# Routing section of the second FFN layer: transpose raw rows and fold the layer norm into the logits, with split aggregation and filler matmuls on the tensor engine

A Trainium2 kernel in raw Bass, reviewed for correctness before it was run.

## The reference

~~~python
import numpy as np
import jax
import jax.numpy as jnp
def _softmax(x, axis=-1):
    return jax.nn.softmax(x, axis=axis)
def _gelu(x):
    return jax.nn.gelu(x, approximate=True)
def _silu(x):
    return jax.nn.silu(x)
def _sigmoid(x):
    return jax.nn.sigmoid(x)
def _layernorm(x, axis=-1, eps=1e-05):
    m = jnp.mean(x, axis=axis, keepdims=True)
    v = jnp.var(x, axis=axis, keepdims=True)
    return (x - m) / jnp.sqrt(v + eps)
def _scatter_add(tgt, idx, src, axis=0):
    return tgt.at[idx].add(src)
def _segment_sum(src, seg, n):
    return jax.ops.segment_sum(src, seg, n)
kernel_name = 'mk_gnn_ffn_d2_gnn_r8_f6a076'
def setup_inputs(seed: int=0):
    np.random.seed(seed)
    _w = jnp.asarray
    def _rec_inputs():
        import jax
        import jax.numpy as jnp
        _gk = jax.random.key(seed)
        x = -0.0002117 + 1 * jax.random.normal(jax.random.fold_in(_gk, 1), (1250, 512), jnp.float32)
        src = jax.random.randint(jax.random.fold_in(_gk, 2), (40000,), 0, 1250, jnp.int32)
        dst = jnp.minimum((1250 * jax.random.uniform(jax.random.fold_in(_gk, 3), (40000,)) ** 2.0).astype(jnp.int32), 9999)
        _o = jnp.argsort(dst, stable=True)
        src = src[_o]
        dst = dst[_o]
        return (x, src, dst)
    x, src, dst = _rec_inputs()
    def _L0_gnn_setup():
        import jax, jax.numpy as jnp
        import numpy as np
        N, E, H, D_IN, D_PRIME = (6250, 100000, 8, 512, 64)
        def _segment_softmax(scores, seg, num_segments):
            smax = jax.ops.segment_max(scores, seg, num_segments=num_segments)
            ex = jnp.exp(scores - smax[seg])
            denom = jax.ops.segment_sum(ex, seg, num_segments=num_segments)
            return ex / denom[seg]
        key = jax.random.key(seed)
        ks = jax.random.split(key, 6)
        x = jax.random.normal(ks[0], (N, D_IN), dtype=jnp.float32)
        edge_index = jax.random.randint(ks[1], (2, E), 0, N)
        Ws = jax.random.normal(ks[2], (H, D_IN, D_PRIME), dtype=jnp.float32) * 0.05
        Wb = jax.random.normal(ks[3], (H, D_PRIME), dtype=jnp.float32) * 0.05
        a_w = jax.random.normal(ks[4], (H, 2 * D_PRIME), dtype=jnp.float32) * 0.05
        a_b = jax.random.normal(ks[5], (H,), dtype=jnp.float32) * 0.05
        return dict(x=x, edge_index=edge_index, Ws=Ws, Wb=Wb, a_w=a_w, a_b=a_b)
    _L0_gnn_all = _L0_gnn_setup()
    _L0_gnn_in = {k: v for k, v in _L0_gnn_all.items() if k in ('Ws', 'Wb', 'a_w', 'a_b')}
    del _L0_gnn_all
    def _L0_ffn_setup():
        import jax, jax.numpy as jnp
        import numpy as np
        B, S, D, E, O = (1024, 256, 512, 16, 512)
        key = jax.random.key(seed)
        k_x, k_wg, k_bg, k_we, k_be = jax.random.split(key, 5)
        scale_g = 1.0 / np.sqrt(D)
        scale_e = 1.0 / np.sqrt(D)
        return {'x': jax.random.normal(k_x, (B, S, D), dtype=jnp.float32), 'Wg': jax.random.uniform(k_wg, (D, E), jnp.float32, -scale_g, scale_g), 'bg': jax.random.uniform(k_bg, (E,), jnp.float32, -scale_g, scale_g), 'We': jax.random.uniform(k_we, (E, D, O), jnp.float32, -scale_e, scale_e), 'be': jax.random.uniform(k_be, (E, O), jnp.float32, -scale_e, scale_e)}
    _L0_ffn_all = _L0_ffn_setup()
    _L0_ffn_in = {k: v for k, v in _L0_ffn_all.items() if k in ('Wg', 'bg', 'We', 'be')}
    del _L0_ffn_all
    def _L1_gnn_setup():
        import jax, jax.numpy as jnp
        import numpy as np
        N_NODES = 6250
        N_EDGES = 50000
        IN_DIM = 512
        OUT_DIM = 512
        key = jax.random.key(seed)
        k1, k2, k3, k4 = jax.random.split(key, 4)
        x = jax.random.normal(k1, (N_NODES, IN_DIM), dtype=jnp.float32)
        edge_index = jax.random.randint(k2, (2, N_EDGES), 0, N_NODES, dtype=jnp.int64)
        W = jax.random.normal(k3, (OUT_DIM, IN_DIM), dtype=jnp.float32) / np.sqrt(IN_DIM)
        b = jax.random.normal(k4, (OUT_DIM,), dtype=jnp.float32) * 0.01
        return {'x': x, 'edge_index': edge_index, 'W': W, 'b': b}
    _L1_gnn_all = _L1_gnn_setup()
    _L1_gnn_in = {k: v for k, v in _L1_gnn_all.items() if k in ('W', 'b')}
    del _L1_gnn_all
    def _L1_ffn_setup():
        import jax, jax.numpy as jnp
        import numpy as np
        B, S, H, E, F = (4, 256, 512, 8, 512)
        key = jax.random.key(seed)
        k = jax.random.split(key, 7)
        x = jax.random.normal(k[0], (B, S, H), dtype=jnp.float32)
        Wr = jax.random.normal(k[1], (H, E), dtype=jnp.float32) / np.sqrt(H)
        br = jnp.zeros((E,), dtype=jnp.float32)
        W1 = jax.random.normal(k[2], (E, H, F), dtype=jnp.float32) / np.sqrt(H)
        b1 = jnp.zeros((E, F), dtype=jnp.float32)
        W2 = jax.random.normal(k[3], (E, F, H), dtype=jnp.float32) / np.sqrt(F)
        b2 = jnp.zeros((E, H), dtype=jnp.float32)
        return {'x': x, 'Wr': Wr, 'br': br, 'W1': W1, 'b1': b1, 'W2': W2, 'b2': b2}
    _L1_ffn_all = _L1_ffn_setup()
    _L1_ffn_in = {k: v for k, v in _L1_ffn_all.items() if k in ('Wr', 'br', 'W1', 'b1', 'W2', 'b2')}
    del _L1_ffn_all
    return {'x': x, 'src': src, 'dst': dst, 'L0_gnn_Ws': _L0_gnn_in['Ws'], 'L0_gnn_Wb': _L0_gnn_in['Wb'], 'L0_gnn_a_w': _L0_gnn_in['a_w'], 'L0_gnn_a_b': _L0_gnn_in['a_b'], 'L0_ffn_Wg': _L0_ffn_in['Wg'], 'L0_ffn_bg': _L0_ffn_in['bg'], 'L0_ffn_We': _L0_ffn_in['We'], 'L0_ffn_be': _L0_ffn_in['be'], 'L1_gnn_W': _L1_gnn_in['W'], 'L1_gnn_b': _L1_gnn_in['b'], 'L1_ffn_Wr': _L1_ffn_in['Wr'], 'L1_ffn_br': _L1_ffn_in['br'], 'L1_ffn_W1': _L1_ffn_in['W1'], 'L1_ffn_b1': _L1_ffn_in['b1'], 'L1_ffn_W2': _L1_ffn_in['W2'], 'L1_ffn_b2': _L1_ffn_in['b2']}
def reference(x, src, dst, L0_gnn_Ws, L0_gnn_Wb, L0_gnn_a_w, L0_gnn_a_b, L0_ffn_Wg, L0_ffn_bg, L0_ffn_We, L0_ffn_be, L1_gnn_W, L1_gnn_b, L1_ffn_Wr, L1_ffn_br, L1_ffn_W1, L1_ffn_b1, L1_ffn_W2, L1_ffn_b2):
    import jax
    import jax.numpy as jnp
    def _L0_gnn_ref(x, edge_index, Ws, Wb, a_w, a_b):
        import jax, jax.numpy as jnp
        import numpy as np
        N, E, H, D_IN, D_PRIME = (6250, 100000, 8, 512, 64)
        def _segment_softmax(scores, seg, num_segments):
            smax = jax.ops.segment_max(scores, seg, num_segments=num_segments)
            ex = jnp.exp(scores - smax[seg])
            denom = jax.ops.segment_sum(ex, seg, num_segments=num_segments)
            return ex / denom[seg]
        v_src, v_tgt = (edge_index[0], edge_index[1])
        n = x.shape[0]
        outs = []
        for h in range(Ws.shape[0]):
            Wx = x @ Ws[h] + Wb[h]
            d = Wx.shape[-1]
            s = Wx[v_tgt] @ a_w[h, :d] + Wx[v_src] @ a_w[h, d:] + a_b[h]
            s = jax.nn.leaky_relu(s, negative_slope=0.2)
            alpha = _segment_softmax(s, v_tgt, n)
            outs.append(jax.ops.segment_sum(alpha[:, None] * Wx[v_src], v_tgt, num_segments=n))
        return jnp.stack(outs, axis=1).reshape(n, -1)
    def _L0_ffn_ref(x, Wg, bg, We, be):
        import jax, jax.numpy as jnp
        import numpy as np
        B, S, D, E, O = (1024, 256, 512, 16, 512)
        scores = jax.nn.softmax(jnp.mean(x, axis=1) @ Wg + bg, axis=-1)
        idx = jnp.argmax(scores, axis=-1)
        gate = jnp.take_along_axis(scores, idx[:, None], axis=-1)
        W_sel = We[idx]
        b_sel = be[idx]
        y = jnp.einsum('bsd,bdo->bso', x, W_sel) + b_sel[:, None, :]
        return gate[:, :, None] * y
    def _L1_gnn_ref(x, edge_index, W, b):
        import jax, jax.numpy as jnp
        import numpy as np
        N_NODES = 6250
        N_EDGES = 50000
        IN_DIM = 512
        OUT_DIM = 512
        n = x.shape[0]
        loops = jnp.arange(n, dtype=edge_index.dtype)
        row = jnp.concatenate([edge_index[0], loops])
        col = jnp.concatenate([edge_index[1], loops])
        deg = jax.ops.segment_sum(jnp.ones(row.shape[0], dtype=x.dtype), row, num_segments=n)
        dis = jax.lax.rsqrt(deg)
        norm = dis[row] * dis[col]
        h = x @ W.T + b
        out = jax.ops.segment_sum(norm[:, None] * h[row], col, num_segments=n)
        return jax.nn.relu(out)
    def _L1_ffn_ref(x, Wr, br, W1, b1, W2, b2):
        import jax, jax.numpy as jnp
        import numpy as np
        B, S, H, E, F = (4, 256, 512, 8, 512)
        b, s, h = x.shape
        xt = x.reshape(-1, h)
        logits = xt @ Wr + br
        probs = jax.nn.softmax(logits, axis=-1)
        G = jnp.max(probs, axis=-1)
        idx = jnp.argmax(probs, axis=-1)
        h1 = jax.nn.relu(jnp.einsum('nh,ehf->nef', xt, W1) + b1)
        eo = jnp.einsum('nef,efh->neh', h1, W2) + b2
        Eout = jnp.take_along_axis(eo, idx[:, None, None], axis=1)[:, 0, :]
        y = G[:, None] * Eout
        return y.reshape(b, s, h)
    edge_index = jnp.stack([src, dst])
    x = x + _L0_gnn_ref(_layernorm(x, axis=-1), edge_index, L0_gnn_Ws, L0_gnn_Wb, L0_gnn_a_w, L0_gnn_a_b)
    x = x + _L0_ffn_ref(_layernorm(x, axis=-1)[None], L0_ffn_Wg, L0_ffn_bg, L0_ffn_We, L0_ffn_be)[0]
    x = x + _L1_gnn_ref(_layernorm(x, axis=-1), edge_index, L1_gnn_W, L1_gnn_b)
    x = x + _L1_ffn_ref(_layernorm(x, axis=-1)[None], L1_ffn_Wr, L1_ffn_br, L1_ffn_W1, L1_ffn_b1, L1_ffn_W2, L1_ffn_b2)[0]
    return x
_drawn_inputs = setup_inputs
def setup_inputs(seed=0):
    import zlib
    import numpy as np
    out = dict(_drawn_inputs(seed))
    spreads = {'L1_ffn_br': (0.0, 0.1), 'L1_ffn_b1': (0.0, 0.311), 'L1_ffn_b2': (0.0, 0.1)}
    factors = {'L0_gnn_a_b': 4.349, 'L0_ffn_be': 6.353, 'L1_gnn_b': 2.976}
    for name, (base, spread) in spreads.items():
        noise = np.random.default_rng([zlib.crc32(name.encode()), seed]).standard_normal(out[name].shape)
        drawn = base * np.exp(spread * noise) if base else spread * noise
        out[name] = jnp.asarray(drawn.astype(out[name].dtype))
    for name, factor in factors.items():
        out[name] = (out[name] * factor).astype(out[name].dtype)
    return out
~~~

## The kernel before

This version passed the check below.

Parts that the change does not touch are left out, as marked.

~~~python
import math
import numpy as np
import concourse.bass as bass
from concourse import mybir
from contextlib import ExitStack
F32 = mybir.dt.float32
F16 = mybir.dt.float16
I32 = mybir.dt.int32
ALU = mybir.AluOpType
ACT = mybir.ActivationFunctionType
AX = mybir.AxisListType
P = 128
NODES, D = 1250, 512
T = (NODES + P - 1) // P
NP = T * P
LAST = NODES - (T - 1) * P
K = D // P
EDGES = 40000
CH = 3
GE = CH * P
NG = (EDGES + GE - 1) // GE
GLAST = EDGES - (NG - 1) * GE
WN = 16
NW = NP // WN
RW = WN * T
NPAIR = NG + NW - 1
LB = 8
LC = LB * CH
NB = NPAIR // LB
MAXPASS = (NG * NW + NPAIR - 1) // NPAIR
H, F = 8, 64
FE = F + 1
E0, E1 = 16, 8
S1 = 208
SPILL = E1 * S1
NO = (NODES - S1 + P - 1) // P
ROW = D + 3 + E1
FAR = 4096
WS = 256.0
RZ = 4
WARM = 16
FILL = 24
BY_ACT = (0, 1, 3, 4, 5, 6, 8, 9)
AT_VALUE, AT_WEIGH, AT_NUMER, AT_LOW = 2, 5, 6, 7
STEEP = 1e30
RX = 4
RW32 = 6
BEGIN = {1 + t: t for t in range(T)}
B_GW = max(BEGIN) + 2
B_CS = B_GW + K
EPS = 1e-5
SLOPE = 0.2
def gnn_ffn_kernel(nc, x_d, src_d, dst_d, Ws_d, Wb_d, aw_d, ab_d, Wg_d, bg_d, We_d, be_d, gW_d, gb_d,
                   Wr_d, br_d, W1_d, b1_d, W2_d, b2_d, out_d):
    ctx = ExitStack()
    with ctx:
        def sb(name, shape, dt=F32):
            return ctx.enter_context(nc.sbuf_tensor(name, shape, dt))
        sems = {}
        def sem(name):
            if name not in sems:
                sems[name] = ctx.enter_context(nc.semaphore(name))
            return sems[name]
        def carve(region, at, shape, dt=F32):
            n = int(np.prod(shape))
            words = n if dt in (F32, I32) else (n + 1) // 2
            v = region[:, at:at + words]
            if dt != F32:
# ... lines 69 to 72 left out
            return v, at + words
        row = sb("row", [P, T, ROW])
        x = row[:, :, 0:D]
        ident = sb("ident", [P, P])
        ident16 = sb("ident16", [P, P], F16)
        tri = sb("tri", [P, P])
        ones = sb("ones", [P, P])
        zero16 = sb("zero16", [P, 400], F16)
        xh_ring = sb("xh_ring", [P, 2, D])
        xT_ring = sb("xT_ring", [P, 2, K, P])
        xTs = xT_ring[:, :, :, :].rearrange("p a k m -> p (a k m)").bitcast(F16).rearrange("p (a c k m) -> p a c k m", a=2, c=2, k=K)
        gb_bc = sb("gb_bc", [P, D])
        be_bc = sb("be_bc", [P, D])
# ... lines 86 to 163 left out
        hT16, o = carve(work, o, [2, 2, K, S1], F16)
        h32 = xT_ring[:, :, :, :].rearrange("p a k m -> p (a k m)")[:, 0:4 * S1].rearrange("p (a b m) -> p a b m", a=2, b=2)
        b2_ring = [gb_bc, be_bc]
        W0T, _ = carve(work, 0, [2, D])
        thrT, _ = carve(work, 0, [NP])
        hs, o = carve(work, 0, [2, D])
        rtmp, o = carve(work, o, [2, D])
        sum_junk = hs[:, 0, :].rearrange("p (k m) -> p k m", k=K)
        gW, _ = carve(work, 1812, [K, D])
# ... lines 173 to 189 left out
        A12, at = carve(small, at, [2, T, H])
        B12, at = carve(small, at, [2, T, H])
        A2 = A12[:, 1, :, :]
        steep, at = carve(small, at, [T, H])
        grp, at = carve(small, at, [8])
        kt, at = carve(small, at, [MAXPASS])
        npass, at = carve(small, at, [1], I32)
        rden, at = carve(small, at, [H])
        msum, at = carve(small, at, [T, K])
        mean, at = carve(small, at, [K])
        gt, at = carve(small, at, [4, E0])
        gs, at = carve(small, at, [8])
        gidx, at = carve(small, at, [1], I32)
        at = 0
        lg, at = carve(small, at, [T, E1])
        mx10, at = carve(small, at, [T])
        em, at = carve(small, at, [T])
        oh, at = carve(small, at, [T, E1])
        osum, at = carve(small, at, [T, E1])
        eq, at = carve(small, at, [T, E1])
        rank, at = carve(small, at, [T])
        first, at = carve(small, at, [T])
        over, at = carve(small, at, [T])
        pos, at = carve(small, at, [T], I32)
        cmp_, at = carve(small, at, [E1, NO])
        tl, at = carve(small, at, [E1])
        cum, at = carve(small, at, [E1])
        base, at = carve(small, at, [E1])
        tcmp, at = carve(small, at, [NO, E1 - 1])
        te_f, at = carve(small, at, [NO])
        te, at = carve(small, at, [NO], I32)
        nspill, at = carve(small, at, [1], I32)
        b1o, at = carve(small, at, [K])
        gsum, at = carve(small, at, [RX, 2])
        gate, at = carve(small, at, [RX, 2])
        gate_ws, at = carve(small, at, [RX, 2])
        iotaM = sb("iotaM", [P, NO])
        iotaJ = sb("iotaJ", [P, NO])
        valid = sb("valid", [P, 1])
        bank = [ctx.enter_context(nc.psum_tensor(f"bank{i}", [P, 512], F32)) for i in range(8)]
        thr_d = nc.dram_tensor("thr_scratch", [H, NP], F32, kind="Internal").ap()
        xp_d = nc.dram_tensor("xperm_scratch", [SPILL + NO * P, ROW], F32, kind="Internal").ap()
        def table_banks(j):
            return (bank[2], bank[3]) if j < 2 else (bank[6], bank[7])
        block = ctx.enter_context(nc.Block())
        def at_least(eng, name, value):
            if isinstance(value, int) and value <= 0:
                return
            eng.wait_ge(sem(name), value)
        def bc(ap, shape):
            return ap.unsqueeze(len(ap.shape)).to_broadcast(shape)
        def targets(engine, off):
            _, at = nc.values_load_multi_w_load_instructions(
                wk[0:1, bass.ds(off, LB)], engines=[engine], min_val=0, max_val=NP - WN,
# ... lines 244 to 250 left out
        def _(sp):
# ... lines 252 to 305 left out
            for e in range(RX):
                load_tokens(e)
            sp.wait_ge(sem("agg_done"), T)
            for e in range(3, RW32):
                load_weights(e)
# ... lines 311 to 337 left out
        def _(g):
# ... lines 339 to 342 left out
            nc.gpsimd.memset(a_blk, 0.0).then_inc(sem("a_zeroed"), 1)
            nc.gpsimd.memset(ones[:, :], 1.0).then_inc(sem("pc"), 1)
            nc.gpsimd.memset(ident[:, :], 0.0).then_inc(sem("pc"), 1)
            g.wait_ge(sem("pc"), 2)
# ... lines 347 to 398 left out
            for t in range(T + 3):
                if t < T:
                    g.wait_ge(sem("relu_made"), t + 1)
                    nc.gpsimd.tensor_tensor(x[:, t, :], x[:, t, :], rtmp[:, t % 2, :], ALU.add).then_inc(sem("x4_made"), 1)
                if t >= 3:
                    scatter(t - 3)
# ... lines 405 to 426 left out
        def _(a):
            act = nc.scalar.activation
            def ln_sqrt(n):
                a.wait_ge(sem("ln_var"), n + 1)
                act(sd[:, n % 2:n % 2 + 1], ve[:, n % 2:n % 2 + 1], ACT.Sqrt).then_inc(sem("ln_sd"), 1)
            def ln_copy(n, b, dst, made="xT_hi"):
                a.wait_ge(sem("xt_psum"), n + 1)
                act(dst, b[:, :].rearrange("p (k m) -> p k m", k=K), ACT.Copy).then_inc(sem(made), 1)
            def ln_norm(n, xt, dst):
                a.wait_ge(sem("ln_rs"), n - T + 1)
                a.wait_ge(sem("xt_psum"), n - 1)
                act(dst, xt, ACT.Identity, bias=nm[:, n % 2:n % 2 + 1], scale=rs[:, n % 2:n % 2 + 1]).then_inc(sem("xh_made"), 1)
            def token_sum(t):
                a.wait_ge(sem("xt_psum"), T + t + 1)
                a.wait_ge(sem("xT_hi"), T + t)
                for k in range(K):
# ... lines 443 to 482 left out
            a.wait_ge(sem("ld_w0"), 16 * (K + 2))
            act(W016[:, 0, :, :], W0.rearrange("p k h f -> p k (h f)"), ACT.Copy, scale=WS).then_inc(sem("weight_hi"), 1)
            a.wait_ge(sem("tables"), 1)
            at = [targets(mybir.EngineType.Activation, 0)]
            for b in range(NB):
# ... lines 488 to 500 left out
                if b - B_GW in range(K):
                    k = b - B_GW
                    a.wait_ge(sem("gwT_psum"), k + 1)
                    act(gWT[:, 0, k, :], bank[6 + k % 2][:, :], ACT.Copy, scale=WS).then_inc(sem("weight_hi"), 1)
                if b == B_CS:
                    for i, n in enumerate((4, 4, 2)):
# ... lines 507 to 536 left out
            def mask(h, m):
# ... lines 538 to 541 left out
                s = BY_ACT[m]
                act(zmask[i % 2], thr_bc[:, h % 2, :], ACT.Sigmoid, bias=steep[:, s, h:h + 1], scale=-STEEP).then_inc(sem("z_made"), 1)
            a.wait_ge(sem("hist_done"), 1)
            hi(0)
# ... lines 546 to 560 left out
            for t in range(T):
                ln_sqrt(T + t)
                ln_norm(T + t, x[:, t, :], xh_ring[:, t % 2, :])
                if 4 + t < T:
                    degree(4 + t)
                if t < T - 1:
                    token_sum(t)
                else:
                    a.wait_ge(sem("mean_ready"), 1)
                ln_copy(T + t, bank[4 + t % 2], x2T[:, t, 0, :, :])
                if t == T - 3:
                    a.wait_ge(sem("dis"), 1)
                    act(dis[:, :], deg[:, :], ACT.Sqrt).then_inc(sem("dis"), 1)
            act(gs[0:1, 6:7], ones[0:1, 0:1], ACT.Exp)
            a.wait_ge(sem("gate"), 2)
            act(gt[0:1, 1, :], gt[0:1, 0, :], ACT.Exp, bias=gs[0:1, 1:2], accum_out=gs[0:1, 2:3]).then_inc(sem("gate"), 1)
            act(gs[0:1, 7:8], ones[0:1, 0:1], ACT.Sqrt)
            for k in range(K):
                a.wait_ge(sem(f"ld_we{k}"), 16)
                act(We[:, 0, k, :], We32[:, k, :], ACT.Copy, scale=WS).then_inc(sem("weight_hi"), 1)
            for t in range(T + 2):
                if t < T:
                    ln_sqrt(2 * T + t)
                    ln_norm(2 * T + t, x[:, t, :], xh_ring[:, t % 2, :])
                    if t >= 2:
                        a.wait_ge(sem("linC"), t - 1)
                    ln_copy(2 * T + t, bank[t % 2], xTs[:, t % 2, 0, :, :])
                if t >= 2:
                    a.wait_ge(sem("hs_made"), t - 1)
                    act(hp[:, t - 2, 0, :], hs[:, t % 2, :], ACT.Copy).then_inc(sem("h_hi"), 1)
            def w_hi(e, l):
                a.wait_ge(sem(f"ld_w32_{e % RW32}"), 32 * (e // RW32 + 1))
                if e >= 2:
                    a.wait_ge(sem(("m1_done", "m2_done")[l]), 2 * (e - 1))
                w = W32[e % RW32][:, l, :, :]
                if l:
                    act(w, w, ACT.Copy, scale=WS).then_inc(sem("w_scaled"), 1)
                    a.wait_ge(sem("w_scaled"), e + 1)
                act(W16[e % 2][l][:, 0, :, :], w, ACT.Copy, scale=1.0 if l else WS).then_inc(sem(f"w_hi{l}"), 1)
            w_hi(0, 1)
            w_hi(0, 0)
            for t in range(T + 1):
                if t < T:
                    a.wait_ge(sem("agg_done"), t + 1)
                    if t >= 2:
                        a.wait_ge(sem("x4_made"), t - 1)
                    act(rtmp[:, t % 2, :], bank[6 + t % 2][:, :], ACT.Relu, scale=dis[:, t:t + 1]).then_inc(sem("relu_made"), 1)
                    ln_sqrt(3 * T + t)
                if t >= 1:
                    if t >= 3:
                        a.wait_ge(sem("linD"), t - 2)
                    ln_copy(3 * T + t - 1, bank[(t - 1) % 2], xT_ring[:, (t - 1) % 2, :, :], "xT_ready")
            a.wait_ge(sem("agg_done"), T)
            w_hi(1, 1)
            w_hi(1, 0)
            a.wait_ge(sem("b1_psum"), 1)
            act(b1T[:, :, :].rearrange("p e k -> p (e k)"), bank[7][:, 0:E1 * K], ACT.Copy).then_inc(sem("b1_made"), 1)
            a.wait_ge(sem("b1_made"), 1)
            def gates(e):
                r = e % RX
                a.wait_ge(sem(f"ld_xs{r}"), 16 * (e // RX + 1))
                for j in range(2):
                    lg_x = xs[:, r, j, D + 3:ROW]
                    act(lg_x, lg_x, ACT.Exp, accum_out=gsum[:, r, j:j + 1]).then_inc(sem("gates_summed"), 1)
            def x_hi(e):
                if e >= 2:
                    a.wait_ge(sem("m1_done"), 2 * (e - 1))
# ... lines 628 to 631 left out
            def hidden(e):
                for q in range(2):
# ... lines 634 to 637 left out
                    for b in range(2):
                        f = 2 * q + b
                        act(h32[:, q, b, :], bank[2 + q][:, b * S1:(b + 1) * S1], ACT.Relu,
                            bias=b1T[:, e, f:f + 1], scale=1.0 / WS).then_inc(sem("h32_made"), 1)
            x_hi(0)
            gates(0)
# ... lines 644 to 657 left out
            with a.If(n > 0):
                with a.Fori(0, n) as i:
# ... lines 660 to 663 left out
                    a.sem_inc(sem("act_step"), 1)
                    act(xT_ring[:, 0, :, :], bank[0][:, :].rearrange("p (k m) -> p k m", k=K), ACT.Copy).then_inc(sem("o_xT"), 1)
                    a.wait_ge(sem("o_m1"), i + 1)
                    a.sem_inc(sem("act_step"), 1)
                    for f in range(K):
                        act(xT_ring[:, 1, f, :], bank[2][:, f * P:(f + 1) * P], ACT.Relu, bias=b1o[:, f:f + 1]).then_inc(sem("o_hT"), 1)
        @block.vector
        def _(v):
            V = nc.vector
# ... lines 673 to 677 left out
            def ln_stats(n, xt, keep=None):
# ... lines 679 to 682 left out
                V.tensor_scalar(ve[:, i:i + 1], m[:, 1:2], EPS, None, ALU.add).then_inc(sem("ln_var"), 1)
            def ln_norm(n, xt, dst, keep=None):
                i = n % 2
                m, r = (mv[:, i, 0:1], rs[:, i:i + 1]) if keep is None else (keep[:, 0:1], keep[:, 1:2])
                v.wait_ge(sem("ln_sd"), n + 1)
                link(V.reciprocal(r, sd[:, i:i + 1]))
                if n >= 2:
                    v.wait_ge(sem("xt_psum"), n - 1)
                V.tensor_scalar(dst, xt, m, r, ALU.subtract, ALU.mult).then_inc(sem("xh_made"), 1)
            def ln_scale(n):
                i = n % 2
                v.wait_ge(sem("ln_sd"), n + 1)
                link(V.reciprocal(rs[:, i:i + 1], sd[:, i:i + 1]))
                V.scalar_tensor_tensor(nm[:, i:i + 1], mv[:, i, 0:1], -1.0, rs[:, i:i + 1], ALU.mult, ALU.mult).then_inc(sem("ln_rs"), 1)
            def xT_low(n, b, xt16):
                v.wait_ge(sem("xT_hi"), n + 1)
                V.tensor_tensor(xt16[:, 1, :, :], b[:, :].rearrange("p (k m) -> p k m", k=K), xt16[:, 0, :, :],
                                ALU.subtract).then_inc(sem("xT_ready"), 1)
            V.memset(zero16[:, :], 0.0).then_inc(sem("zero16_set"), 1)
            V.memset(C2, 0.0).then_inc(sem("C_zeroed"), 1)
            v.wait_ge(sem("ld_edges"), 64)
# ... lines 704 to 863 left out
            for t in range(T):
# ... lines 865 to 872 left out
                link(V.tensor_scalar(rden[:, :], num[:, :, F], 1e-30, None, ALU.max))
                link(V.reciprocal(rden[:, :], rden[:, :]))
                link(V.tensor_tensor(num[:, :, 0:F], num[:, :, 0:F], bc(rden, [P, H, F]), ALU.mult))
                xt = x[:, t, :]
# ... lines 877 to 883 left out
                if t == T - 3:
                    v.wait_ge(sem("deg_made"), T)
                    V.tensor_scalar(deg[:, :], deg[:, :], 1.0, None, ALU.add).then_inc(sem("dis"), 1)
                if t == T - 1:
                    v.wait_ge(sem("dis"), 2)
                    V.reciprocal(dis[:, :], dis[:, :]).then_inc(sem("dis"), 1)
            t = T - 1
            v.wait_ge(sem("xt_psum"), T + t + 1)
            V.tensor_reduce(msum[:, t, :], bank[4 + t % 2][:, :].rearrange("p (k m) -> p k m", k=K), AX.X, ALU.add).then_inc(sem("mean_ready"), 1)
            v.wait_ge(sem("mean_ready"), 1)
            v.wait_ge(sem("xT_hi"), 2 * T - 1)
            V.tensor_reduce(mean, msum.rearrange("p t k -> p k t"), AX.X, ALU.add).then_inc(sem("mean_ready"), 1)
            v.wait_ge(sem("xT_hi"), 2 * T)
            xT_low(T + t, bank[4 + t % 2], x2T[:, t, :, :, :])
            v.wait_ge(sem("ld_w1"), 96)
            v.wait_ge(sem("gate"), 1)
            link(V.scalar_tensor_tensor(gt[0:1, 0, :], bank[2][0:1, 0:E0], 1.0 / NODES, bg[:, :], ALU.mult, ALU.add))
            link(V.tensor_reduce(gs[0:1, 0:1], gt[0:1, 0, :], AX.X, ALU.max))
            V.tensor_scalar(gs[0:1, 1:2], gs[0:1, 0:1], -1.0, None, ALU.mult).then_inc(sem("gate"), 1)
            link(V.scalar_tensor_tensor(gt[0:1, 2, :], gt[0:1, 0, :], gs[0:1, 0:1], iota16[0:1, :], ALU.is_ge, ALU.mult))
            link(V.tensor_reduce(gs[0:1, 3:4], gt[0:1, 2, :], AX.X, ALU.min))
            V.tensor_scalar(gidx[0:1, :], gs[0:1, 3:4], 99.0, None, ALU.add).then_inc(sem("gate_idx"), 1)
            v.wait_ge(sem("gate"), 3)
            V.reciprocal(gs[0:1, 4:5], gs[0:1, 2:3]).then_inc(sem("gate"), 1)
            v.wait_ge(sem("gate"), 5)
            link(V.tensor_copy(gs[:, 5:6], bank[7][:, 0:1]))
            v.wait_ge(sem("dis"), 3)
            for k in range(K):
                v.wait_ge(sem("weight_hi"), 2 + K + k + 1)
                V.scalar_tensor_tensor(We[:, 1, k, :], We32[:, k, :], WS, We[:, 0, k, :], ALU.mult, ALU.subtract).then_inc(sem("weight_lo"), 1)
            v.wait_ge(sem("ld_be"), 16)
            def x3(t):
                v.wait_ge(sem("ff_done"), t + 1)
                tmp = num[:, :, :].rearrange("p h f -> p (h f)")[:, 0:D]
                V.scalar_tensor_tensor(tmp, bank[2 + t % 2][:, :], 1.0 / WS, be_bc[:, :], ALU.mult, ALU.add).then_inc(sem("ff_used"), 1)
                v.wait_ge(sem("ff_used"), t + 1)
                link(V.scalar_tensor_tensor(x[:, t, :], tmp, gs[:, 5:6], x[:, t, :], ALU.mult, ALU.add))
                ln_stats(2 * T + t, x[:, t, :])
            def message(t):
                v.wait_ge(sem("linC"), t + 1)
                if t >= 2:
                    v.wait_ge(sem("h_lo"), t - 1)
                V.scalar_tensor_tensor(hs[:, t % 2, :], bank[4 + t % 2][:, :], 1.0 / WS, gb_bc[:, :], ALU.mult, ALU.add).then_inc(sem("h_used"), 1)
                v.wait_ge(sem("h_used"), t + 1)
                V.tensor_scalar(hs[:, t % 2, :], hs[:, t % 2, :], dis[:, t:t + 1], None, ALU.mult).then_inc(sem("hs_made"), 1)
            for t in range(T + 2):
                if t < T:
                    x3(t)
                if 1 <= t <= T:
                    xT_low(2 * T + t - 1, bank[(t - 1) % 2], xTs[:, (t - 1) % 2, :, :, :])
                if t < T:
                    ln_scale(2 * T + t)
                if t >= 2:
                    message(t - 2)
            def split_w1(e):
                v.wait_ge(sem("w_hi0"), e + 1)
                w = W16[e % 2][0]
                V.scalar_tensor_tensor(w[:, 1, :, :], W32[e % RW32][:, 0, :, :], WS, w[:, 0, :, :],
                                       ALU.mult, ALU.subtract).then_inc(sem("w_lo0"), 1)
            split_w1(0)
            def logits(t):
                v.wait_ge(sem("linD"), t + 1)
                V.tensor_tensor(lg[:, t, :], bank[2 + t % 2][:, 0:E1], br_bc[:, :], ALU.add).then_inc(sem("lg_made"), 1)
                v.wait_ge(sem("lg_made"), t + 1)
                link(V.tensor_reduce(mx10[:, t:t + 1], lg[:, t, :], AX.X, ALU.max))
                V.tensor_scalar(row[:, t, D + 3:ROW], lg[:, t, :], mx10[:, t:t + 1], None, ALU.subtract)
                link(V.scalar_tensor_tensor(eq[:, t, :], lg[:, t, :], mx10[:, t:t + 1], iota8[:, :], ALU.is_ge, ALU.mult))
                link(V.tensor_reduce(em[:, t:t + 1], eq[:, t, :], AX.X, ALU.min))
                V.tensor_scalar(first[:, t:t + 1], em[:, t:t + 1], float(S1), 99.0 * S1, ALU.mult, ALU.add)
                if t < T - 1:
                    ins = V.tensor_scalar(oh[:, t, :], iota8[:, :], em[:, t:t + 1], None, ALU.is_equal)
                else:
                    ins = V.tensor_scalar(oh[:, t, :], iota8[:, :], em[:, t:t + 1], valid[:, 0:1], ALU.is_equal, ALU.mult)
                ins.then_inc(sem("oh_made"), 1)
                v.wait_ge(sem("oh_made"), t + 1)
                if t:
                    V.tensor_tensor(osum[:, t, :], osum[:, t - 1, :], oh[:, t, :], ALU.add).then_inc(sem("osum_made"), 1)
                else:
                    V.tensor_copy(osum[:, 0, :], oh[:, 0, :]).then_inc(sem("osum_made"), 1)
                v.wait_ge(sem("osum_made"), t + 1)
            def place(t):
                v.wait_ge(sem("rank_psum"), t + 1)
                link(V.tensor_tensor(eq[:, t, :], bank[4 + t % 2][:, 0:E1], oh[:, t, :], ALU.mult))
                link(V.tensor_reduce(rank[:, t:t + 1], eq[:, t, :], AX.X, ALU.add))
                link(V.tensor_scalar(over[:, t:t + 1], rank[:, t:t + 1], float(S1), float(FAR), ALU.is_ge, ALU.mult))
                V.scalar_tensor_tensor(pos[:, t:t + 1], rank[:, t:t + 1], first[:, t:t + 1], over[:, t:t + 1],
                                       ALU.add, ALU.add).then_inc(sem("pos_ready"), 1)
            for t in range(T + 1):
                if t < T:
                    v.wait_ge(sem("x4_made"), t + 1)
                    ln_stats(3 * T + t, x[:, t, :], row[:, t, D:D + 2])
                    ln_norm(3 * T + t, x[:, t, :], xh_ring[:, t % 2, :], row[:, t, D:D + 2])
                if t >= 1:
                    logits(t - 1)
                if t >= 2:
                    place(t - 2)
            place(T - 1)
            v.wait_ge(sem("total_psum"), 1)
            link(V.tensor_tensor(cmp_, iotaM[:, :].unsqueeze(1).to_broadcast([P, E1, NO]), bc(bank[6][:, 0:E1], [P, E1, NO]), ALU.is_lt))
            link(V.tensor_reduce(tl, cmp_, AX.X, ALU.add))
            link(V.tensor_tensor_scan(cum, ones[:, 0:E1], tl, 0.0, ALU.mult, ALU.add))
            link(V.tensor_tensor(tcmp, bc(iotaJ[:, :], [P, NO, E1 - 1]), cum[:, 0:E1 - 1].unsqueeze(1).to_broadcast([P, NO, E1 - 1]), ALU.is_ge))
            link(V.tensor_reduce(te_f, tcmp, AX.X, ALU.add))
            V.tensor_copy(te, te_f)
            V.tensor_copy(nspill[0:1, :], cum[0:1, E1 - 1:E1]).then_inc(sem("te_ready"), 1)
            split_w1(1)
            def norm_rows(e):
                r = e % RX
                v.wait_ge(sem(f"ld_xs{r}"), 16 * (e // RX + 1))
                if e:
                    v.wait_ge(sem("xs_psum"), 2 * e)
                for j in range(2):
                    ins = V.tensor_scalar(xh_ring[:, j, :], xs[:, r, j, 0:D], xs[:, r, j, D:D + 1], xs[:, r, j, D + 1:D + 2],
                                          ALU.subtract, ALU.mult)
                    ins.then_inc(sem("xs_normed"), 1)
# ... lines 999 to 1012 left out
            def add_bias(e):
# ... lines 1014 to 1016 left out
                v.wait_ge(sem("gates_summed"), 2 * (e + 1))
                link(V.reciprocal(gate[:, r, :], gsum[:, r, :]))
                V.tensor_scalar(gate_ws[:, r, :], gate[:, r, :], 1.0 / WS, None, ALU.mult)
                for j in range(2):
# ... lines 1021 to 1051 left out
            with v.If(n > 0):
# ... lines 1053 to 1059 left out
                with v.Fori(0, n) as i:
# ... lines 1061 to 1070 left out
                    v.sem_inc(sem("dve_step"), 1)
                    V.reciprocal(gate[:, 0, 0:1], gsum[:, 0, 0:1]).then_inc(sem("o_rows"), 1)
                    v.wait_ge(sem("o_rows"), 3 * i + 2)
                    v.sem_inc(sem("dve_step"), 1)
# ... lines 1075 to 1083 left out
        def _(pe):
            mm = nc.tensor.matmul
            def transposes(src, b, name):
                for k in range(K):
                    ins = nc.tensor.transpose(b[:, k * P:(k + 1) * P], src[:, k * P:(k + 1) * P], ident[:, :])
                ins.then_inc(sem(name), 1)
            def tile_T(n, src, b):
                pe.wait_ge(sem("xh_made"), n + 1)
                if n >= 2:
                    pe.wait_ge(sem("xT_ready"), n - 1)
                transposes(src, b, "xt_psum")
            def linear(lhs, rhs, out, name=None):
# ... lines 1096 to 1099 left out
            PASSES = ((0, 0), (1, 0), (0, 1))
# ... lines 1101 to 1107 left out
            mm(bank[5][0:NG, 0:1], tri[0:NG, 0:NG], grp[0:NG, 2:3], start=True, stop=True)
            mm(bank[4][0:1, NPAIR:NPAIR + 1], ones[0:NG, 0:1], grp[0:NG, 2:3], start=True, stop=True).then_inc(sem("rb_psum"), 1)
            def lin_a(t, k):
                if k == 0:
                    if t == 0:
                        pe.wait_ge(sem("weight_lo"), 2)
                    pe.wait_ge(sem("xT_ready"), t + 1)
                    if t >= 2:
                        pe.wait_ge(sem("evacA"), t - 1)
# ... lines 1117 to 1123 left out
            def second_weights(k):
                if k == 0:
                    pe.wait_ge(sem("xT_ready"), T)
                    pe.wait_ge(sem("ld_gw"), 16)
                if k >= 2:
# ... lines 1129 to 1139 left out
            def pair_matmuls(p):
                pe.wait_ge(sem("picks"), p + 1)
                for j in range(CH):
# ... lines 1143 to 1148 left out
                    mm(q_ps[:, o], ones16[0:NG, :], wneg[0:NG, :], start=False, stop=True)
                mm(bank[4][0:1, 0:NPAIR], ones16[0:NG, 0:1], wneg[0:NG, :], start=True, stop=True).then_inc(sem("table_psum"), 1)
            def count(base, slot, k):
                pe.wait_ge(sem("onehots"), base + (k + 1))
# ... lines 1153 to 1236 left out
            for h in range(H):
                if h >= 2:
                    pe.wait_ge(sem("raw_made"), 4 * (h - 1))
                for b in range(4):
                    w = min(3, T - 3 * b) * 2 * FE
                    mm(bank[4 * (h % 2) + b][:, 0:w], zero16[:, 0:P], zero16[:, 0:w], start=True, stop=False)
                pe.wait_ge(sem("v_lo"), h + 1)
                for s in range(T):
                    i = h * T + s
                    pe.wait_ge(sem("cz_made"), i + 1)
                    for t in range(T):
                        for part in range(2):
                            ins = mm(acc_region(h, t), cz[:, i % RZ, t * P:(t + 1) * P],
                                     VP[:, s, part, h, :, :].rearrange("p b f -> p (b f)"), start=False,
                                     stop=s == T - 1 and part == 1 and (t % 3 == 2 or t == T - 1))
                    ins.then_inc(sem("cz_used"), 1)
                pe.wait_ge(sem("cz_used"), (h + 1) * T)
                pe.sem_inc(sem("acc_done"), 1)
            def all_edges(t):
                if t >= 2:
                    pe.wait_ge(sem("U_used"), t - 1)
                for g2 in range(2):
                    for s in range(T):
                        for part in range(2):
                            ins = mm(bank[2 * (t % 2) + g2][:, 0:4 * FE].rearrange("p (h f) -> p h f", f=FE), C[:, s, t * P:(t + 1) * P],
                                     VP[:, s, part, 4 * g2:4 * g2 + 4, 1, :], start=s == 0 and part == 0,
                                     stop=s == T - 1 and part == 1)
                ins.then_inc(sem("U_done"), 1)
            pe.wait_ge(sem("raw_made"), 4 * (H - 1))
            all_edges(0)
            all_edges(1)
            pe.wait_ge(sem("raw_made"), 4 * H)
            for t in range(T):
                tile_T(T + t, xh_ring[:, t % 2, :], bank[4 + t % 2])
                if t + 2 < T:
                    all_edges(t + 2)
            pe.wait_ge(sem("ld_w1"), 96)
            pe.wait_ge(sem("mean_ready"), 2)
            for k in range(K):
                ins = mm(bank[2][0:1, 0:E0], mean[:, k:k + 1], Wg[:, k, :], start=k == 0, stop=k == K - 1)
            ins.then_inc(sem("gate"), 1)
            pe.wait_ge(sem("gate"), 4)
            mm(bank[7][:, 0:1], ones[0:1, :], gs[0:1, 4:5], start=True, stop=True).then_inc(sem("gate"), 1)
            def ff(t):
                pe.wait_ge(sem("xT_ready"), T + t + 1)
                if t >= 2:
                    pe.wait_ge(sem("ff_used"), t - 1)
                linear16(x2T[:, t, :, :, :], We, bank[2 + t % 2][:, :], "ff_done")
            def lin_c(t):
                pe.wait_ge(sem("xT_ready"), 2 * T + t + 1)
                if t >= 2:
                    pe.wait_ge(sem("h_used"), t - 1)
                linear16(xTs[:, t % 2, :, :, :], gWT, bank[4 + t % 2][:, :], "linC")
            for _ in range(FILL):
                mm(bank[6][:, 0:400], zero16[:, 0:P], zero16[:, :], start=True, stop=True)
            pe.wait_ge(sem("xT_ready"), T + 2)
            for k in range(K):
                pe.wait_ge(sem("weight_hi"), 2 + K + k + 1)
                for t in range(2):
                    for xp in range(2):
                        mm(bank[2 + t][:, :], x2T[:, t, xp, k, :], We[:, 0, k, :], start=k == 0 and xp == 0, stop=False)
                pe.wait_ge(sem("weight_lo"), 2 + K + k + 1)
                for t in range(2):
                    ins = mm(bank[2 + t][:, :], x2T[:, t, 0, k, :], We[:, 1, k, :], start=False, stop=k == K - 1)
                    if k == K - 1:
                        ins.then_inc(sem("ff_done"), 1)
            for t in range(T + 1):
                if t < T:
                    tile_T(2 * T + t, xh_ring[:, t % 2, :], bank[t % 2])
                if t >= 1:
                    lin_c(t - 1)
                if t + 2 < T:
                    ff(t + 2)
            pe.wait_ge(sem("loops"), 1)
            pe.wait_ge(sem("h_lo"), T)
            def agg(t):
                if t >= 2:
                    pe.wait_ge(sem("relu_made"), t - 1)
                for s in range(T):
                    for part in range(2):
                        ins = mm(bank[6 + t % 2][:, :], C[:, s, t * P:(t + 1) * P], hp[:, s, part, :],
                                 start=s == 0 and part == 0, stop=s == T - 1 and part == 1)
                ins.then_inc(sem("agg_done"), 1)
            def lin_d(t):
                pe.wait_ge(sem("xT_ready"), 3 * T + t + 1)
                if t >= 2:
                    pe.wait_ge(sem("lg_made"), t - 1)
                linear(xT_ring[:, t % 2, :, :], lambda k: Wr[:, k, :], bank[2 + t % 2][:, 0:E1], "linD")
            def ranks(t):
                pe.wait_ge(sem("oh_made"), t + 1)
                if t >= 2:
                    pe.wait_ge(sem("pos_ready"), t - 1)
                out = bank[4 + t % 2][:, 0:E1]
                ins = mm(out, tri[:, :], oh[:, t, :], start=True, stop=t == 0)
                if t:
                    pe.wait_ge(sem("osum_made"), t)
                    ins = mm(out, ones[:, :], osum[:, t - 1, :], start=False, stop=True)
                ins.then_inc(sem("rank_psum"), 1)
            agg(0)
            agg(1)
            for t in range(T):
                tile_T(3 * T + t, xh_ring[:, t % 2, :], bank[t % 2])
                if t + 2 < T:
                    agg(t + 2)
                lin_d(t)
                if t:
                    ranks(t - 1)
            ranks(T - 1)
            pe.wait_ge(sem("relu_made"), T)
            pe.wait_ge(sem("osum_made"), T)
            mm(bank[6][:, 0:E1], ones[:, :], osum[:, T - 1, :], start=True, stop=True).then_inc(sem("total_psum"), 1)
            nc.tensor.transpose(bank[7][:, 0:E1 * K], b1_nat[:, :], ident[0:E1 * K, 0:E1 * K]).then_inc(sem("b1_psum"), 1)
            def token_T(e):
                pe.wait_ge(sem("xs_normed"), 2 * (e + 1))
                for q in range(2):
                    if e:
                        pe.wait_ge(sem("x_lo"), 2 * (e - 1) + q + 1)
                    for kk in range(2):
                        k = 2 * q + kk
                        for j, m in enumerate((P, S1 - P)):
                            c = kk * S1 + j * P
                            ins = nc.tensor.transpose(bank[q][:, c:c + m], xh_ring[0:m, j, k * P:(k + 1) * P], ident[0:m, 0:m])
                    ins.then_inc(sem("xs_psum"), 1)
            PARTS = ((0, 0), (1, 0), (0, 1))
# ... lines 1361 to 1412 left out
_INS = ['x', 'src', 'dst', 'L0_gnn_Ws', 'L0_gnn_Wb', 'L0_gnn_a_w', 'L0_gnn_a_b', 'L0_ffn_Wg', 'L0_ffn_bg',
        'L0_ffn_We', 'L0_ffn_be', 'L1_gnn_W', 'L1_gnn_b', 'L1_ffn_Wr', 'L1_ffn_br', 'L1_ffn_W1', 'L1_ffn_b1',
        'L1_ffn_W2', 'L1_ffn_b2']
def kernel(**inputs):
# ... lines 1417 to 1420 left out
    for name in _INS:
        a = np.ascontiguousarray(inputs[name])
        arrays[f"in_{name}"] = a
        args.append(nc.dram_tensor(f"in_{name}", a.shape, mybir.dt.from_np(a.dtype), kind="ExternalInput").ap())
    args.append(nc.dram_tensor("out", (NODES, D), F32, kind="ExternalOutput").ap())
# ... lines 1426 to 1429 left out
~~~

## The change

The router of the last layer no longer waits for normalised rows. The tensor engine transposes the raw residual `x`, multiplies by `Wr`, and the vector engine applies the layer norm afterwards as `rs * (x @ Wr) + (br - mean * rs * sum(Wr))`, with the column sums of `Wr` made once by a ones-matmul. Each aggregation is cut into two halves so that routing matmuls can run between them. A few zero matmuls keep the array busy in the last two trips, when no aggregation is left.

~~~diff
--- before.py
+++ after.py
@@ -39,8 +39,9 @@
 WS = 256.0
 RZ = 4
 WARM = 16
 FILL = 24
+FILL_G = 5
 BY_ACT = (0, 1, 3, 4, 5, 6, 8, 9)
 AT_VALUE, AT_WEIGH, AT_NUMER, AT_LOW = 2, 5, 6, 7
 STEEP = 1e30
 RX = 4
@@ -201,8 +202,10 @@
         gs, at = carve(small, at, [8])
         gidx, at = carve(small, at, [1], I32)
         at = 0
         lg, at = carve(small, at, [T, E1])
+        offs, at = carve(small, at, [T, E1])
+        nmr, at = carve(small, at, [T])
         mx10, at = carve(small, at, [T])
         em, at = carve(small, at, [T])
         oh, at = carve(small, at, [T, E1])
         osum, at = carve(small, at, [T, E1])
@@ -224,8 +227,9 @@
         gate, at = carve(small, at, [RX, 2])
         gate_ws, at = carve(small, at, [RX, 2])
         iotaM = sb("iotaM", [P, NO])
         iotaJ = sb("iotaJ", [P, NO])
+        wr_sum = sb("wr_sum", [P, E1])
         valid = sb("valid", [P, 1])
         bank = [ctx.enter_context(nc.psum_tensor(f"bank{i}", [P, 512], F32)) for i in range(8)]
         thr_d = nc.dram_tensor("thr_scratch", [H, NP], F32, kind="Internal").ap()
         xp_d = nc.dram_tensor("xperm_scratch", [SPILL + NO * P, ROW], F32, kind="Internal").ap()
@@ -598,19 +602,30 @@
                     a.wait_ge(sem("w_scaled"), e + 1)
                 act(W16[e % 2][l][:, 0, :, :], w, ACT.Copy, scale=1.0 if l else WS).then_inc(sem(f"w_hi{l}"), 1)
             w_hi(0, 1)
             w_hi(0, 0)
-            for t in range(T + 1):
-                if t < T:
-                    a.wait_ge(sem("agg_done"), t + 1)
-                    if t >= 2:
-                        a.wait_ge(sem("x4_made"), t - 1)
-                    act(rtmp[:, t % 2, :], bank[6 + t % 2][:, :], ACT.Relu, scale=dis[:, t:t + 1]).then_inc(sem("relu_made"), 1)
-                    ln_sqrt(3 * T + t)
-                if t >= 1:
-                    if t >= 3:
-                        a.wait_ge(sem("linD"), t - 2)
-                    ln_copy(3 * T + t - 1, bank[(t - 1) % 2], xT_ring[:, (t - 1) % 2, :, :], "xT_ready")
+            def relu(t):
+                a.wait_ge(sem("agg_done"), t + 1)
+                if t >= 2:
+                    a.wait_ge(sem("x4_made"), t - 1)
+                act(rtmp[:, t % 2, :], bank[6 + t % 2][:, :], ACT.Relu, scale=dis[:, t:t + 1]).then_inc(sem("relu_made"), 1)
+            def rows_copy(t):
+                if t >= 2:
+                    a.wait_ge(sem("linD"), t - 1)
+                ln_copy(3 * T + t, bank[t % 2], xT_ring[:, t % 2, :, :], "xT_ready")
+            relu(0)
+            ln_sqrt(3 * T)
+            relu(1)
+            for t in range(T):
+                rows_copy(t)
+                if t == T - 2:
+                    rows_copy(T - 1)
+                if t + 1 < T:
+                    ln_sqrt(3 * T + t + 1)
+                if t + 2 < T:
+                    relu(t + 2)
+                if t == T - 2:
+                    break
             a.wait_ge(sem("agg_done"), T)
             w_hi(1, 1)
             w_hi(1, 0)
             a.wait_ge(sem("b1_psum"), 1)
@@ -905,8 +920,9 @@
             V.tensor_scalar(gidx[0:1, :], gs[0:1, 3:4], 99.0, None, ALU.add).then_inc(sem("gate_idx"), 1)
             v.wait_ge(sem("gate"), 3)
             V.reciprocal(gs[0:1, 4:5], gs[0:1, 2:3]).then_inc(sem("gate"), 1)
             v.wait_ge(sem("gate"), 5)
+            V.tensor_copy(wr_sum[:, :], bank[7][:, E1:2 * E1])
             link(V.tensor_copy(gs[:, 5:6], bank[7][:, 0:1]))
             v.wait_ge(sem("dis"), 3)
             for k in range(K):
                 v.wait_ge(sem("weight_hi"), 2 + K + k + 1)
@@ -942,9 +958,9 @@
                                        ALU.mult, ALU.subtract).then_inc(sem("w_lo0"), 1)
             split_w1(0)
             def logits(t):
                 v.wait_ge(sem("linD"), t + 1)
-                V.tensor_tensor(lg[:, t, :], bank[2 + t % 2][:, 0:E1], br_bc[:, :], ALU.add).then_inc(sem("lg_made"), 1)
+                V.scalar_tensor_tensor(lg[:, t, :], bank[2 + t % 2][:, 0:E1], row[:, t, D + 1:D + 2], offs[:, t, :], ALU.mult, ALU.add).then_inc(sem("lg_made"), 1)
                 v.wait_ge(sem("lg_made"), t + 1)
                 link(V.tensor_reduce(mx10[:, t:t + 1], lg[:, t, :], AX.X, ALU.max))
                 V.tensor_scalar(row[:, t, D + 3:ROW], lg[:, t, :], mx10[:, t:t + 1], None, ALU.subtract)
                 link(V.scalar_tensor_tensor(eq[:, t, :], lg[:, t, :], mx10[:, t:t + 1], iota8[:, :], ALU.is_ge, ALU.mult))
@@ -967,17 +983,23 @@
                 link(V.tensor_reduce(rank[:, t:t + 1], eq[:, t, :], AX.X, ALU.add))
                 link(V.tensor_scalar(over[:, t:t + 1], rank[:, t:t + 1], float(S1), float(FAR), ALU.is_ge, ALU.mult))
                 V.scalar_tensor_tensor(pos[:, t:t + 1], rank[:, t:t + 1], first[:, t:t + 1], over[:, t:t + 1],
                                        ALU.add, ALU.add).then_inc(sem("pos_ready"), 1)
+            def row_offsets(t):
+                v.wait_ge(sem("ln_sd"), 3 * T + t + 1)
+                link(V.reciprocal(row[:, t, D + 1:D + 2], sd[:, t % 2:t % 2 + 1]))
+                link(V.scalar_tensor_tensor(nmr[:, t:t + 1], row[:, t, D:D + 1], -1.0, row[:, t, D + 1:D + 2], ALU.mult, ALU.mult))
+                link(V.scalar_tensor_tensor(offs[:, t, :], wr_sum[:, :], nmr[:, t:t + 1], br_bc[:, :], ALU.mult, ALU.add))
             for t in range(T + 1):
                 if t < T:
                     v.wait_ge(sem("x4_made"), t + 1)
                     ln_stats(3 * T + t, x[:, t, :], row[:, t, D:D + 2])
-                    ln_norm(3 * T + t, x[:, t, :], xh_ring[:, t % 2, :], row[:, t, D:D + 2])
                 if t >= 1:
                     logits(t - 1)
                 if t >= 2:
                     place(t - 2)
+                if t < T:
+                    row_offsets(t)
             place(T - 1)
             v.wait_ge(sem("total_psum"), 1)
             link(V.tensor_tensor(cmp_, iotaM[:, :].unsqueeze(1).to_broadcast([P, E1, NO]), bc(bank[6][:, 0:E1], [P, E1, NO]), ALU.is_lt))
             link(V.tensor_reduce(tl, cmp_, AX.X, ALU.add))
@@ -1275,8 +1297,10 @@
             for k in range(K):
                 ins = mm(bank[2][0:1, 0:E0], mean[:, k:k + 1], Wg[:, k, :], start=k == 0, stop=k == K - 1)
             ins.then_inc(sem("gate"), 1)
             pe.wait_ge(sem("gate"), 4)
+            for k in range(K):
+                mm(bank[7][:, E1:2 * E1], ones[:, :], Wr[:, k, :], start=k == 0, stop=k == K - 1)
             mm(bank[7][:, 0:1], ones[0:1, :], gs[0:1, 4:5], start=True, stop=True).then_inc(sem("gate"), 1)
             def ff(t):
                 pe.wait_ge(sem("xT_ready"), T + t + 1)
                 if t >= 2:
@@ -1308,16 +1332,17 @@
                 if t + 2 < T:
                     ff(t + 2)
             pe.wait_ge(sem("loops"), 1)
             pe.wait_ge(sem("h_lo"), T)
-            def agg(t):
-                if t >= 2:
+            def agg(t, half):
+                if t >= 2 and half == 0:
                     pe.wait_ge(sem("relu_made"), t - 1)
-                for s in range(T):
+                for s in range(half * T // 2, (half + 1) * T // 2):
                     for part in range(2):
                         ins = mm(bank[6 + t % 2][:, :], C[:, s, t * P:(t + 1) * P], hp[:, s, part, :],
                                  start=s == 0 and part == 0, stop=s == T - 1 and part == 1)
-                ins.then_inc(sem("agg_done"), 1)
+                if half:
+                    ins.then_inc(sem("agg_done"), 1)
             def lin_d(t):
                 pe.wait_ge(sem("xT_ready"), 3 * T + t + 1)
                 if t >= 2:
                     pe.wait_ge(sem("lg_made"), t - 1)
@@ -1331,17 +1356,30 @@
                 if t:
                     pe.wait_ge(sem("osum_made"), t)
                     ins = mm(out, ones[:, :], osum[:, t - 1, :], start=False, stop=True)
                 ins.then_inc(sem("rank_psum"), 1)
-            agg(0)
-            agg(1)
+            def rows_T(t):
+                pe.wait_ge(sem("x4_made"), t + 1)
+                pe.wait_ge(sem("xT_ready"), 3 * T + t - 1)
+                transposes(x[:, t, :], bank[t % 2], "xt_psum")
+            def stay_warm():
+                for _ in range(FILL_G):
+                    mm(bank[7 - T % 2][:, 0:400], zero16[:, 0:P], zero16[:, :], start=True, stop=True)
+            for t in range(2):
+                agg(t, 0)
+                agg(t, 1)
             for t in range(T):
-                tile_T(3 * T + t, xh_ring[:, t % 2, :], bank[t % 2])
+                rows_T(t)
                 if t + 2 < T:
-                    agg(t + 2)
+                    agg(t + 2, 0)
+                else:
+                    pe.wait_ge(sem("relu_made"), T - 1)
+                    stay_warm()
                 lin_d(t)
                 if t:
                     ranks(t - 1)
+                if t + 2 < T:
+                    agg(t + 2, 1)
             ranks(T - 1)
             pe.wait_ge(sem("relu_made"), T)
             pe.wait_ge(sem("osum_made"), T)
             mm(bank[6][:, 0:E1], ones[:, :], osum[:, T - 1, :], start=True, stop=True).then_inc(sem("total_psum"), 1)
~~~

## The check

The check is the build for the chip, then a run in the instruction-level simulator with its race detector on. The run must end, and the outputs must be finite and agree with the reference within bounds. The ways it can end:

A. it passes
B. a data race: two accesses to the same memory (SBUF, PSUM or DRAM) that nothing orders, a PSUM bank conflict among them
C. a semaphore race: a wait that different increments can meet, or an increment or clear that is not ordered with a wait and can change what the wait sees
D. deadlock or hang: instructions wait on each other for ever, whether the build finds the cycle, the simulator stops, or the run times out
E. NaN or inf turns up in an output or on the way
F. wrong values: finite, but they differ from the reference by more than the check allows
G. a read of memory that was never written or still holds another tile's data, or an access out of bounds
H. the build refuses the kernel: no space, an operand or instruction that the hardware rules do not allow, or a check of the builder such as low-precision accumulation
I. the chip stops the program with an error

## The review, before the run

Sizes: T = 10, K = 4, E1 = 8. Aggregation t writes `bank[6 + t % 2]`, and `relu(t)` on the scalar engine reads it.

**PSUM banks 6 and 7 (least trust).**
- The ordinary reuse rule is in `agg`: `pe.wait_ge(sem("relu_made"), t - 1)`. Before aggregation t overwrites its bank, relu t-2 must be done.
- The filler branch runs at t = 8 and t = 9. It waits `relu_made >= T - 1 = 9`, which proves that relu(0) to relu(8) are done. Relu(8) reads `bank[6]`, so the wait frees bank 6.
- `stay_warm` writes `bank[7 - T % 2]`. With T = 10 that is `bank[7]`, columns 0 to 399, with `start=True`. Bank 7 holds aggregation 9, and its reader relu(9) raises `relu_made` to 10, which nobody has waited for.

Other edges at tensor-engine trip 8 might still order the two:
- `rows_T(8)` waits `x4_made >= 9`, which follows relu(8) only.
- It also waits `xT_ready >= 3T + 7`, which is `rows_copy(6)`. On the scalar engine that precedes relu(8).
- `lin_d(8)` needs `rows_copy(8)`, which does follow relu(9), but it is issued after the filler.
- The scalar engine runs `rows_copy(7)`, `ln_sqrt(3T+8)`, `relu(9)`. Relu(9) starts after `agg_done` 10, at the end of tensor-engine trip 7. Only four transposes then stand before the filler.

So the filler's write of bank 7 and relu(9)'s read are unordered. If the filler is early, it zeroes 400 columns of the last tile's aggregation. If they overlap, it is the same-bank collision that the Trainium skill's PSUM page describes. The t = 9 filler is safe, because `rows_T(9)` waits `x4_made >= 10`, which follows relu(9).

**Split aggregation.** The halves cover s = 0–4 and 5–9. Start and stop flags fall on the first and last matmul, and `agg_done` rises once per tile. Between the halves only banks 2/3 and 4/5 are written. Safe.

**Transposes.** `rows_T` waits `x4_made` for its data and `xT_ready >= 3T+t-1` for bank t%2. This is the same count as the old `tile_T`. Safe.

**`xT_ring`.** `rows_copy(t)` waits `linD >= t-1`, so `lin_d(t-2)` has finished reading. Safe.

**`ve` and `sd`.** `ln_stats(t)` follows `row_offsets(t-1)`, which waited `ln_sd`. `ln_sqrt` waits `ln_var`. Both rings of two are covered.

**Deadlock.** At t = T-2 the scalar engine runs `rows_copy(9)` before `ln_sqrt(3T+9)`. `rows_T(9)` needs relu(9) and `ranks(7)`. The latter needs logits(7), whose offsets use `ln_sqrt(3T+7)`, already done. There is no cycle. The gpsimd add and scatter order also closes.

**`wr_sum`.** Four matmuls accumulate in `bank[7][:, 8:16]`, then column 0 starts its own group. That clears bits, not data. The vector copy follows `gate >= 5`. The tensor engine has passed `ld_w1 >= 96`. Aggregation 1 reuses the bank only after `h_lo >= T`. Safe.

**`row` and offsets.** The reciprocal, `nmr` and `offs` are linked. The scatter waits for `pos_ready`, which comes later. Only one operand of the logits instruction is in PSUM.

**Numerics.** The identity is exact algebra, all in fp32, with small means. Argmax flips are unlikely.

**Space.** The second carve of `small` grows from 586 to 676 words. The size of `small` is not shown, so a small risk of a refused build remains. The buffers shown in the first carve are dead by the time the moved ones are written.

Chances: A 6, B 82, C 2, D 1, E 1, F 5, G 1, H 2, I 0.

Forecast: B.

## The result

The version failed with a data race.

~~~text
PsumBankConflict: PSUM bank conflict (core 0): Activation READ(bank7) and the earlier PE WRITE(bank7) both use PSUM bank 7, partitions 0-31, and nothing orders them: the earlier instruction is PE instruction #3783 and engine Activation is only synchronized with PE instructions through #3774. Two engines may not access one 2048-byte PSUM bank within the same 32-partition quadrant at the same time, reads included and whether or not their bytes overlap (here partitions 0-127 on PE and 0-127 on Activation): the bank is one single-ported RAM per partition and the hardware does not arbitrate. On trn2 the NEFF runs to completion and NRT reports TRAINIUM_NC_ERROR_TYPE_PSUM_COLLISION (NRT_EXEC_COMPLETED_WITH_ERR, code 1004), a colliding read can return corrupted data and a colliding Activation or DVE write is mostly dropped; measured for every pairing of a PE write, an Activation read or write and a DVE read or write in one block, clean across quadrants and across banks. Order the two with a semaphore wait, or put them on different banks. (neuron-cc's scheduler fences such pairs, in a pass concourse does not run; Tile serializes the accesses to each PSUM bank.)
Prior Instruction I-10891 :  PE Matmult out=[dt.float32@bank7_set:[[512, 128], [1, 400]]] in=[dt.float16@zero16_set:[[400, 128], [1, 400]], dt.float16@zero16_set:[[400, 128], [1, 128]]] start_tensor_calc=True stop_tensor_calc=True tile_size=(128, 128) tile_position=(0, 0) 
Current Instruction I-2791 : ACT Activation wait:S[x4_made]>=8 out=[dt.float32@work_set+1536:[[3860, 128], [1, 512]]] in=[dt.float32@bank7_set:[[512, 128], [1, 512]], 0, dt.float32@dis_set+9:[[10, 128], [1, 1]], 0] func=ActivationFunctionType.Relu  update:S[relu_made]++1
~~~

## The repair

A later version passed the same check. Against the failing version:

~~~diff
--- before.py
+++ after.py
@@ -1357,19 +1357,19 @@
                     pe.wait_ge(sem("osum_made"), t)
                     ins = mm(out, ones[:, :], osum[:, t - 1, :], start=False, stop=True)
                 ins.then_inc(sem("rank_psum"), 1)
             def rows_T(t):
                 pe.wait_ge(sem("x4_made"), t + 1)
                 pe.wait_ge(sem("xT_ready"), 3 * T + t - 1)
                 transposes(x[:, t, :], bank[t % 2], "xt_psum")
             def stay_warm():
                 for _ in range(FILL_G):
-                    mm(bank[7 - T % 2][:, 0:400], zero16[:, 0:P], zero16[:, :], start=True, stop=True)
+                    mm(bank[6][:, 0:400], zero16[:, 0:P], zero16[:, :], start=True, stop=True)
             for t in range(2):
                 agg(t, 0)
                 agg(t, 1)
             for t in range(T):
                 rows_T(t)
                 if t + 2 < T:
                     agg(t + 2, 0)
                 else:
                     pe.wait_ge(sem("relu_made"), T - 1)
~~~

## Why

**The fault.** `stay_warm` fills the bank of the last aggregation tile, while the wait in front of it covers the tiles only up to the one before.

- `agg` writes `bank[6 + t % 2]` and `relu(t)` reads it on the scalar engine. With T = 10, tile 8 is in bank 6 and tile 9 in bank 7.
- The guard is `pe.wait_ge(sem("relu_made"), T - 1)`, that is, nine increments: relu(0) to relu(8). This frees bank 6.
- The fill goes to `bank[7 - T % 2][:, 0:400]`, which is bank 7. Its reader, relu(9), raises `relu_made` to 10, and nothing before trip 8's fill waits for that.

For any T the expression `7 - T % 2` names tile T-1's bank. The bank that the wait frees is `6 + T % 2`. The parity is inverted relative to the guard.

**Order of events.** The last matmul of `agg(9, 1)`, at the end of tensor-engine trip 7, raises `agg_done` to 10. Trip 8 begins with `rows_T(8)`. It waits for `x4_made` at 9, which follows relu(8), and `xT_ready` at 37, which is `rows_copy(6)`. Four transposes follow, then the guard, then five fills.

The scalar engine runs `rows_copy(7)`, `ln_sqrt(3T + 8)` and `relu(9)` in that order. That `ln_sqrt` waits for `ln_var`, which the vector engine raises only after its own wait for `x4_made` at 9 and the row statistics. The increment that lets the tensor engine go on therefore reaches relu(9) only through another engine's work, so the fill can come first.

**The message.** The prior instruction writes 400 columns of bank 7 from `zero16` with start and stop both set, which is the form of the fill. The current one is a Relu with `wait:S[x4_made]>=8` and the scale operand `dis_set+9`; `relu(t)` waits for t - 1, so t = 9. The fill must be trip 8's, because trip 9's stands after a wait for `x4_made` at 10, which follows relu(9).

The numbers #3774 and #3783 are nine apart, which equals four transposes and five fills. If only those instructions are numbered, #3774 is the last matmul of `agg(9, 1)` and #3783 the fifth fill. How waits are numbered is not shown.

**The repair.** One line changes: the fill goes to `bank[6]`. At trip 8 the guard has already shown that relu(8), bank 6's last reader there, is finished. No aggregation uses the bank afterwards. Its next use is the `total_psum` matmul, issued later on the same engine. Bank 7 is left alone until relu(9) has read it, and the later transpose into bank 7 stands after `pe.wait_ge(sem("relu_made"), T)`.

This is a cure, because the unordered write no longer exists. The constant suits an even T; `bank[6 + T % 2]` would express the rule (not run). Raising the guard to T would also order the pair, but would make the tensor engine wait for relu(9) (not run).

The folded layer norm, the split aggregation, `wr_sum` and the reordered scalar loop are untouched by the repair, and the repaired version passes with them.

**Not settled.** The run stopped at the conflict, so no wrong output value was seen. It does not show whether the two accesses overlapped in time or by how much the fill came first.

## On a chip

Yes, it can do harm. By the code, a fill that lands before relu(9) replaces 400 columns of the last tile's aggregation with zeros; by the Trainium skill's PSUM page, accesses that overlap raise `PSUM_COLLISION` with status 1004 and the colliding read mostly returns wrong data. How often either would happen on a chip is not shown by any run.

## The review in hindsight

The forecast was right, and so was the place. The deciding step was to set the count against the parity: the wait "proves that relu(0) to relu(8) are done. Relu(8) reads `bank[6]`, so the wait frees bank 6", while `7 - T % 2` gives bank 7. It then looked for another edge that might order relu(9) before the fill, in both waits of `rows_T(8)` and in `lin_d(8)`, and found none. It also cleared the trip 9 fill by `x4_made >= 10`, which leaves the one trip that the message fits.

One point was left short. The review lists `rows_copy(7)`, `ln_sqrt(3T+8)`, `relu(9)` but says only "Only four transposes then stand before the filler". It did not follow that `ln_sqrt` to the vector engine's `ln_var`, which needs `x4_made` at 9 as `rows_T(8)` does. That would have shown that relu(9) can still be held up by the vector engine when the tensor engine goes on. The race does not depend on it.

## What to carry to other kernels

When filler matmuls are added to a PSUM ring, treat each as a real write: work out the bank index with numbers, and find the semaphore value that shows that bank's last reader has finished. Where one engine makes the reads in order and each raises the semaphore once, a wait for n covers readers 0 to n-1, so the bank chosen must belong to one of those and have no later reader pending. Zeros do not make the write harmless, because a start matmul overwrites the data, and the skill's PSUM rule orders engines by bank and quadrant, not by value.
